# A change to a kernel

A Trainium2 kernel in raw Bass. Each change is traced through the code before it is run; then its result is given, and at the end why.

## The inputs

From the reference program:

~~~python
kernel_name = 'mk_adj_ffn_d4_adj_r2_64be09'
~~~

The reference program's inputs, by name, type and shape:

~~~text
x: float32 [128, 128, 128]
adj: float32 [128, 128, 128]
L0_gnn_W: float32 [128, 128]
L0_gnn_b: float32 [128]
L0_gnn_alpha: float32 []
L0_ffn_Wg: float32 [128, 8]
L0_ffn_bg: float32 [8]
L0_ffn_bias: float32 [8]
L0_ffn_W1: float32 [8, 128, 256]
L0_ffn_b1: float32 [8, 256]
L0_ffn_W2: float32 [8, 256, 128]
L0_ffn_b2: float32 [8, 128]
L1_gnn_W_rel: float32 [128, 128]
L1_gnn_b_rel: float32 [128]
L1_gnn_W_root: float32 [128, 128]
L1_gnn_ln_gamma: float32 [128]
L1_gnn_ln_beta: float32 [128]
L1_ffn_W1: float32 [128, 512]
L1_ffn_b1: float32 [512]
L1_ffn_Wg: float32 [512, 8]
L1_ffn_bg: float32 [8]
L1_ffn_Wd: float32 [8, 512, 128]
L1_ffn_bd: float32 [8, 128]
L2_gnn_gamma: float32 [128]
L2_gnn_beta: float32 [128]
L2_gnn_W_self: float32 [128, 128]
L2_gnn_W_neigh: float32 [128, 128]
L2_ffn_attention_mask: float32 [8, 1, 1, 2048]
L2_ffn_wr: float32 [128, 1]
L2_ffn_br: float32 [1]
L2_ffn_w1: float32 [128, 512]
L2_ffn_b1: float32 [512]
L2_ffn_w2: float32 [512, 128]
L2_ffn_b2: float32 [128]
L3_gnn_W1: float32 [5, 128, 256]
L3_gnn_b1: float32 [5, 256]
L3_gnn_W2: float32 [5, 256, 128]
L3_gnn_b2: float32 [5, 128]
L3_gnn_fusion_w: float32 [5]
L3_ffn_W_gat: float32 [128, 16]
L3_ffn_att_src: float32 [4, 4]
L3_ffn_att_dst: float32 [4, 4]
L3_ffn_b_gat: float32 [16]
L3_ffn_ln_gamma: float32 [16]
L3_ffn_ln_beta: float32 [16]
L3_ffn_W1: float32 [4, 128, 256]
L3_ffn_b1: float32 [4, 256]
L3_ffn_W2: float32 [4, 256, 128]
L3_ffn_b2: float32 [4, 128]
L3_ffn_edge_index: int32 [2, 524288]
~~~

## The kernel

This version passes the check below. Parts that the changes do not touch are left out, as marked.

~~~python
from contextlib import ExitStack
import concourse.bass as bass
import numpy as np
from concourse import mybir
F32, BF16 = mybir.dt.float32, mybir.dt.bfloat16
I32, U32 = mybir.dt.int32, mybir.dt.uint32
ALU, ACT, AX = mybir.AluOpType, mybir.ActivationFunctionType, mybir.AxisListType
P = 128
B, N, D = 128, 128, 128
NODES = B * N
EDGES = 524288
G = 4
NET_TURNS = B // G
NORMS = 10
HIDS, YS = 24, 16
# ... lines 16 to 25 left out
BIG, HUGE = 1e30, 3e38
# ... lines 27 to 48 stand in the diff
        ("L3_ffn_att_src", HE), ("L3_ffn_att_dst", HE), ("L3_ffn_b_gat", HE), ("L3_ffn_ln_gamma", HE),
# ... lines 50 to 61 left out
def build(nc, x_in, adj_in, adjT_in, edges, rows_in_dram, consts_in, expert_biases, mats, out):
# ... lines 63 to 69 stand in the diff
    carry_rows = nc.dram_tensor("carry_rows", (P, 2 * CARRY), F32).ap()
    with ExitStack() as ctx:
        def sb(name, shape, dt=F32, stack=ctx):
            return stack.enter_context(nc.sbuf_tensor(name, shape, dt))
        def bank(name, shape=(P, 512)):
            return ctx.enter_context(nc.psum_tensor(name, list(shape), F32))
        def sem(name):
            return ctx.enter_context(nc.semaphore(name))
        T = bank("T")
# ... lines 79 to 86 stand in the diff
        for name, n in CONSTS:
            const[name] = consts[:, at:at + n]
            at += n
        ident, iota, before, earlier, falling, cut_row = (
# ... lines 91 to 97 left out
        (wt0, wg0, w1_0, w2_0, w_rel, w_root, w1_1, wg1, wd_1, w_self, w_neigh, wr, w1_2, w2_2, w1_3, w2_3, w_gat,
         w1_4, w2_4, b1_0, b1_1, b1_2, b1_3, b1_4) = (mat[name] for name, _ in MATS)
        b2_0 = sb("b2_0", [G * 8, G * D])
# ... lines 101 to 108 stand in the diff
        eps = sb("eps", [P, 1])
        one = sb("one", [P, 1])
# ... lines 111 to 119 stand in the diff
        ZT, NBT, AGT = (sb(n, [P, G * N]) for n in ("ZT", "NBT", "AGT"))
# ... lines 121 to 140 left out
        bits = sb("bits", [P, CHUNK], I32)
        bitsf = bits[:, :].bitcast(F32)
        with ExitStack() as sorting:
            POS_t = sb("POS", [P, TILES], F32, sorting)
            VAL_t = sb("VAL", [P, TILES], F32, sorting)
# ... lines 146 to 163 stand in the diff
        owner_row = sb("owner_row", [P, ROW])
        end_place, end_part = sb("end_place", [P, P], I32), sb("end_part", [P, P], I32)
# ... lines 166 to 182 left out
# ... lines 183 to 189 stand in the diff
        vector_ticks, variance_ready, deviation_ready, vector_steps = (
            sem(n) for n in ("vector_ticks", "variance_ready", "deviation_ready", "vector_steps"))
        outputs_ready, outputs_used, adj_loaded, adj_rows_used = (
            sem(n) for n in ("outputs_ready", "outputs_used", "adj_loaded", "adj_rows_used"))
        degrees_ready, degree_roots_ready, x_loaded, results_stored = (
            sem(n) for n in ("degrees_ready", "degree_roots_ready", "x_loaded", "results_stored"))
# ... lines 196 to 213 left out
        pre_ready, softplus_steps, joint_mixed_ready, joint_mixed_copied = (
            sem(n) for n in ("pre_ready", "softplus_steps", "joint_mixed_ready", "joint_mixed_copied"))
        joint_hidden_ready, joint_hidden_done, joint_values_ready, joint_values_copied = (
            sem(n) for n in ("joint_hidden_ready", "joint_hidden_done", "joint_values_ready", "joint_values_copied"))
        joints_stacked, joints_ready, edges_loaded, loops_made = (
# ... lines 219 to 258 stand in the diff
            link(ins)
            eng.sem_inc(vector_ticks, 1)
# ... lines 261 to 278 left out
        def vector_network(eng, t, slot):
            count = [0]
            def link(ins):
                ins.then_inc(vector_steps, 1)
                count[0] += 1
                eng.wait_ge(vector_steps, t * NET_STEPS + count[0])
# ... lines 285 to 429 left out
            for k, name in enumerate(("L3_ffn_att_src", "L3_ffn_att_dst")):
# ... lines 431 to 434 left out
                    link(ins)
# ... lines 436 to 442 stand in the diff
            def evacuate(k, dst):
                eng.wait_ge(turned, t * 8 + k)
                eng.activation(dst[:, :], T[:, :], ACT.Copy).then_inc(turned_copied, 1)
            def hidden(n, func, bias):
                eng.wait_ge(hidden_ready, t * HIDS + n + 1)
                eng.activation(HT[:, n % 4, :], HP[n % 2][:, :], func, bias=bias).then_inc(hidden_done, 1)
            def gate_columns(k):
                eng.wait_ge(gates_turned, t * 2 + k)
                eng.activation(CT[:, :], T[0:G * 8, 0:P], ACT.Copy).then_inc(gate_columns_ready, 1)
            eng.wait_ge(degrees_ready, t + 1)
# ... lines 453 to 480 stand in the diff
            evacuate(6, NBT)
# ... lines 482 to 485 left out
            eng.wait_ge(softplus_steps, t * 2 + 1)
# ... lines 487 to 496 stand in the diff
            eng.wait_ge(joint_mixed_ready, t + 1)
            eng.activation(UT[:, :], T[:, 0:GROUPS * GJ], ACT.Copy).then_inc(joint_mixed_copied, 1)
# ... lines 499 to 509 left out
        def tensor_network(eng, t, slot):
# ... lines 511 to 517 left out
            def hidden(n, w, src):
                if n >= 2:
                    eng.wait_ge(hidden_done, t * HIDS + n - 1)
                eng.matmul(HP[n % 2][:, :], w, src[:, :], start=True, stop=True).then_inc(hidden_ready, 1)
# ... lines 522 to 645 left out
        def hold(eng, sem, value, ticks):
            eng.wait_ge(sem, value)
            eng.sem_inc(ticks, 1)
# ... lines 649 to 659 left out
        def sync_network(eng, t, more=True):
            if more:
                hold(eng, adj_rows_used, t + 1, sync_ticks)
                load_adj(eng, t + 1)
                hold(eng, x_used, t + 1, sync_ticks)
                load_x(eng, t + 1)
                hold(eng, mixed2_ready, t + 1, sync_ticks)
                load_adjT(eng, t + 1)
            hold(eng, joints_ready, t + 1, sync_ticks)
            for g in range(G):
                eng.dma_start(ZS[g * JOINTS:(g + 1) * JOINTS, :], Z[0:JOINTS, g, :]).then_inc(joints_stacked, 16)
            if more:
                hold(eng, joint_degrees_ready, t + 1, sync_ticks)
                load_blocks(eng, t + 1)
            hold(eng, fused_ready, t + 1, sync_ticks)
            for g in range(G):
                eng.dma_start(FB[:, g, :], F[g * JOINTS:(g + 1) * JOINTS, :]).then_inc(fused_back, 16)
            hold(eng, table_ready, t + 1, sync_ticks)
            eng.dma_start(table[bass.ds(t * G * N, G * N), :].rearrange("(g n) c -> n g c", g=G),
                          TAB[:, :, :]).then_inc(results_stored, 16)
# ... lines 680 to 686 stand in the diff
            link(eng.tensor_copy(VAL.bitcast(I32)[:, 0:LOOPS], loop_ids[:, :]))
            for c in range(0, TILES, CHUNK):
                cs = slice(c, c + CHUNK)
                link(eng.tensor_scalar(bits[:, :], POS.bitcast(I32)[:, cs], 7, None, ALU.logical_shift_right))
                link(eng.tensor_copy(high[:, cs], bits[:, :]))
                link(eng.tensor_scalar(bits[:, :], POS.bitcast(I32)[:, cs], 127, None, ALU.bitwise_and))
# ... lines 693 to 701 stand in the diff
        def vector_count(eng, t):
            for u in range(UNROLL):
                b = u % 2
                eng.wait_ge(pairs_counted, t * UNROLL + max(u - 1, 0) + FREE)
                onehot_of(eng, OH[:, b, :, :], digit, t * (4 * UNROLL) + 4 * u)
                onehot_of(eng, OH2[:, b, :, :], high, t * (4 * UNROLL) + 4 * u).then_inc(pairs_ready, 1)
        def tensor_count(eng, t):
            for u in range(UNROLL):
                b = u % 2
                eng.wait_ge(pairs_ready, t * UNROLL + u + 1)
                for k in range(4):
                    ins = eng.matmul(T[:, 0:P], OH[:, b, :, k], OH2[:, b, :, k], start=False, stop=False,
                                     skip_group_check=True)
                ins.then_inc(pairs_counted, 1)
        def vector_bases(eng, link):
# ... lines 717 to 821 stand in the diff
                link(eng.tensor_tensor(begun[:, :, :], first_place[:, :].unsqueeze(1).broadcast_to([P, OWN, P]), cuts,
# ... lines 823 to 902 left out
        def vector_scan_turn(eng, t, more=True):
            count = [0]
            def link(ins):
                ins.then_inc(scan_steps, 1)
                count[0] += 1
                eng.wait_ge(scan_steps, t * SCAN_STEPS + count[0] + 2)
# ... lines 909 to 919 left out
        def pool_gather(eng, t):
            for h in range(2):
                hold(eng, sources_ready, t * 2 + h + 1, pool_ticks)
                hold(eng, states_ready, t * 2 + h + FREE, pool_ticks)
                for j in range(SPAN):
                    eng.indirect_dma_start(rows_in[:, h, j * ROW:(j + 1) * ROW], None, table,
                                           bass.IndirectOffsetOnAxis(source[:, h, j:j + 1].bitcast(U32), 0),
                                           bounds_check=NODES - 1, oob_is_err=False).then_inc(gathered[h], 16)
        def load_indices(eng, t, h):
            eng.dma_start(indices[:, h, :], order_rows[:, bass.ds((t * 2 + h) * SPAN, SPAN)]).then_inc(indices_loaded[h], 16)
        def sync_scan(eng, t, more=True):
# ... lines 931 to 985 left out
            def link(ins):
                ins.then_inc(tail_steps, 1)
                count[0] += 1
                eng.wait_ge(tail_steps, t * TAIL_STEPS + count[0])
# ... lines 990 to 1080 left out
        def tensor_tail(eng, t):
            def hidden(n):
                if n >= 2:
                    eng.wait_ge(tail_hidden_done, t * 8 + n - 1 + FREE)
                eng.matmul(HP[n % 2][:, :], w1_4[:, n * D:(n + 1) * D], ZT[:, :], start=True, stop=True)\
                    .then_inc(tail_hidden_ready, 1)
# ... lines 1087 to 1114 left out
        def sync_tail(eng, t, more=True):
# ... lines 1116 to 1121 left out
            eng.dma_start(out[bass.ds(t * G, G)].rearrange("g n d -> n g d"), XIN[:, :, :]).then_inc(out_stored, 16)
        def pool_setup(eng):
# ... lines 1124 to 1131 stand in the diff
                .then_inc(edges_loaded, 16)
            eng.dma_start(VAL.bitcast(I32)[:, LOOPS:TILES], edges[0].rearrange("(p c) -> p c", p=P))\
# ... lines 1134 to 1137 left out
            for name, _ in MATS:
                eng.dma_start(mat[name][:, :], mats[name]).then_inc(weights_loaded, 16)
            eng.wait_ge(cleared, 1)
            for tile, bias, n in ((b2_0, 0, 8), (b2_1, 1, 8), (b2_4, 2, EXPERTS)):
                for g in range(G):
                    eng.dma_start(tile[g * n:(g + 1) * n, g * D:(g + 1) * D], expert_biases[bias])\
# ... lines 1144 to 1151 stand in the diff
            eng.memset(b2_0[:, :], 0.0)
# ... lines 1153 to 1161 stand in the diff
            eng.memset(eps[:, :], EPS)
# ... lines 1163 to 1169 stand in the diff
            eng.tensor_scalar(share[:, :], fusion, share_sum[:, 0:1], None, ALU.subtract).then_inc(fusion_shifted, 1)
# ... lines 1171 to 1175 left out
# ... lines 1176 to 1212 stand in the diff
                sync_scan(sp, t)
# ... lines 1214 to 1216 left out
            sp.wait_ge(carry_ready, 1)
            sp.dma_start(carry_rows, carry_out[:, :]).then_inc(carry_stored, 16)
# ... lines 1219 to 1221 left out
            sp.wait_ge(out_stored, NET_TURNS * 16 + FREE)
# ... lines 1223 to 1238 stand in the diff
                                    bounds_check=NODES - 1, oob_is_err=False).then_inc(owner_row_loaded, 16)
            with pool.Fori(0, SCAN_TURNS) as t:
                pool_gather(pool, t)
            for h in range(2):
                pool.wait_ge(states_stored[h], SCAN_TURNS * 16 + FREE)
            pool.wait_ge(carry_stored, 16)
            with pool.Fori(0, NET_TURNS) as t:
                pool_tail(pool, t)
        @block.scalar
# ... lines 1248 to 1256 stand in the diff
            act.activation(chain[:, 0, :], chain[:, 0, :], ACT.Exp)
            act.activation(chain[:, 2, :], chain[:, 2, :], ACT.Exp).then_inc(chain_exps_ready, 1)
# ... lines 1259 to 1261 left out
        def _(dve):
            chain_count = [0]
            def link(ins):
                ins.then_inc(vector_links, 1)
                chain_count[0] += 1
                dve.wait_ge(vector_links, chain_count[0])
            def first_link(ins, n=[0]):
# ... lines 1269 to 1288 stand in the diff
            with dve.Fori(0, SCAN_TURNS - 1) as t:
# ... lines 1290 to 1295 left out
        def _(pe):
            pe.wait_ge(bf_consts_ready, 1)
# ... lines 1298 to 1300 left out
            pe.matmul(T[:, 0:P], zeros_b[:, :], zeros_b[:, :], start=False, stop=True,
# ... lines 1302 to 1309 stand in the diff
            with pe.Fori(0, NET_TURNS) as t:
                tensor_tail(pe, t)
def kernel(**inputs):
# ... lines 1313 to 1342 left out
    tables = {
        "ident": np.eye(P, dtype=np.float32), "iota": np.tile(np.arange(P, dtype=np.float32), (P, 1)),
        "before": lower.T, "earlier": lower, "falling": np.tile(np.arange(8, 0, -1, dtype=np.float32), (P, 1)),
# ... lines 1346 to 1363 left out
~~~

## The check

Each version is built for the chip and then run in the instruction-level simulator with its race detector on. The run must end, and the outputs must be finite and agree with the reference within bounds. A version can fail by a data race, a semaphore race, a deadlock, NaN or inf, wrong values, a read of memory that it has not written, or a refusal by the build. The simulator fills memory that was never written with NaN and refuses most reads of bytes that still belong to an earlier tile.

## Change 1, to the kernel above

~~~diff
--- before.py
+++ after.py
@@ -27,22 +27,20 @@
 LOOPS = NODES // P
 TILES = LOOPS + EDGES // P
 PLACES = TILES * P
-BLOCKS = TILES // P
 WIDTH = PLACES // P
 CHUNK = TILES // 4
 UNROLL = 4
 TURNS = TILES // (4 * UNROLL)
 SCATTERS = TILES // 32
-LOOP_BIT = 1 << 21
-EMPTY = 1 << 22
 FAR = 1 << 20
 SPAN = 64
 SCAN_TURNS = WIDTH // (2 * SPAN)
 OWN = 32
+TILES_FREE = 8
 FREE = 1
 SLOTS = 22
 RANK_NETS = TURNS // SLOTS
-NET_STEPS, RANK_STEPS, SCAN_STEPS, TAIL_STEPS = 95, 5, 30, 39
+NET_STEPS, RANK_STEPS, SCAN_STEPS, TAIL_STEPS = 95, 2, 30, 39
 ROWS = [("L0_gnn_b", D), ("L0_gnn_alpha", 1), ("L0_ffn_bg", 8), ("L0_ffn_bias", 8), ("L1_gnn_ln_gamma", D),
         ("L1_gnn_ln_beta", D), ("L1_gnn_b_rel", D), ("L1_ffn_bg", 8), ("L2_gnn_gamma", D), ("L2_gnn_beta", D),
         ("L2_ffn_br", 1), ("L2_ffn_b2", D), ("L3_gnn_b2", GROUPS * D), ("L3_gnn_fusion_w", GROUPS),
@@ -63,7 +61,6 @@
     table = nc.dram_tensor("table", (NODES, ROW), F32).ap()
     x_mid = nc.dram_tensor("x_mid", (NET_TURNS, P, G * D), F32).ap()
     zT_mid = nc.dram_tensor("zT_mid", (NET_TURNS, P, G * D), F32).ap()
-    by_low = nc.dram_tensor("by_low", (PLACES, 1), F32).ap()
     order = nc.dram_tensor("order", (PLACES, 1), I32).ap()
     order_rows = order.rearrange("(p c) o -> p (c o)", p=P)
     state_rows = nc.dram_tensor("state_rows", (P, WIDTH * ROW), F32).ap()
@@ -79,8 +76,8 @@
         HP = [bank(f"HP{i}") for i in range(2)]
         Y = [bank(f"Y{i}", (P, 4, D)) for i in range(2)]
         T4 = T[:, :].rearrange("p (g d) -> p g d", g=4)
-        RP = [bank(f"RP{i}") for i in range(2)]
-        RT = bank("RT", (P, 4, P))
+        KEYS, LOOK, NEXT = bank("KEYS"), bank("LOOK"), bank("NEXT", (P, P))
+        TURNED = LOOK[:, 0:2 * P].bitcast(BF16)
         consts = sb("consts", [P, CONST_TOTAL])
         at = 0
         const = {}
@@ -101,8 +98,7 @@
         b2_1 = sb("b2_1", [G * 8, G * D])
         b2_4 = sb("b2_4", [G * EXPERTS, G * D])
         wr_wide = sb("wr_wide", [P, P])
-        before_b = sb("before_b", [P, P], BF16)
-        ones_b = sb("ones_b", [P, P], BF16)
+        ident_b, ident128_b = sb("ident_b", [P, P], BF16), sb("ident128_b", [P, P], BF16)
         zeros_b = sb("zeros_b", [P, P], BF16)
         ones = sb("ones", [P, P])
         zeros = sb("zeros", [P, P])
@@ -111,9 +107,9 @@
         gate_bias0 = sb("gate_bias0", [P, 8])
         share = sb("share", [P, GROUPS])
         share_sum = sb("share_sum", [P, 1])
-        count, countT = sb("count", [P, P]), sb("countT", [P, P])
+        count = sb("count", [P, P])
         totals = sb("totals", [P, P])
-        base_low, base_high = sb("base_low", [P, P]), sb("base_high", [P, P])
+        base_high = sb("base_high", [P, P])
         first_place, last_place = sb("first_place", [P, P]), sb("last_place", [P, P])
         XIN, A, AT, X, Z, H, XS, NB, R, W, SP = (
             sb(n, [P, G, D]) for n in ("XIN", "A", "AT", "X", "Z", "H", "XS", "NB", "R", "W", "SP"))
@@ -146,18 +142,17 @@
             POS, VAL = POS_t[:, :], VAL_t[:, :]
             digit = sb("digit", [P, TILES], BF16, sorting)
             high = sb("high", [P, TILES], BF16, sorting)
-            bits2 = sb("bits2", [P, CHUNK], I32, sorting)
             loop_ids = sb("loop_ids", [P, LOOPS], I32, sorting)
             OH = sb("OH", [P, 2, P, 4], BF16, sorting)
             OH2 = sb("OH2", [P, 2, P, 4], BF16, sorting)
             iota4 = sb("iota4", [P, P, 4], BF16, sorting)
-            picked = sb("picked", [P, 4, P], F32, sorting)
-            places = sb("places", [P, 4, P], F32, sorting)
-            run = sb("run", [P, 2, P], F32, sorting)
-            place16 = sb("place16", [P, 16], F32, sorting)
-            skip16 = sb("skip16", [P, 16], F32, sorting)
+            OHT = sb("OHT", [P, 4 * P], F32, sorting)
+            picked = sb("picked", [P, 8, P], F32, sorting)
+            next_place = sb("next_place", [P, 2, P], F32, sorting)
+            place16, equal16, skip16, key16 = (sb(n, [P, 16], F32, sorting)
+                                               for n in ("place16", "equal16", "skip16", "key16"))
             stage_place = sb("stage_place", [P, 2, 16], I32, sorting)
-            stage_value = sb("stage_value", [P, 2, 16], F32, sorting)
+            stage_value = sb("stage_value", [P, 2, 16], I32, sorting)
         begun = sb("begun", [P, OWN, P], BF16)
         begun_sum = sb("begun_sum", [P, P])
         owner = sb("owner", [P, 1], I32)
@@ -183,7 +178,7 @@
         denominator = sb("denominator", [P, G, HEADS])
         agg = sb("agg", [P, G, HE])
         tail_gate = sb("tail_gate", [P, G, EXPERTS])
-        scattered = [sem(f"scattered{i}") for i in range(4)]
+        scattered = [sem(f"scattered{i}") for i in range(2)]
         indices_loaded = [sem(f"indices_loaded{i}") for i in range(2)]
         gathered = [sem(f"gathered{i}") for i in range(2)]
         states_stored = [sem(f"states_stored{i}") for i in range(2)]
@@ -219,40 +214,39 @@
             sem(n) for n in ("joints_stacked", "joints_ready", "edges_loaded", "loops_made"))
         pairs_counted, pairs_ready, counts_ready, count_copied = (
             sem(n) for n in ("pairs_counted", "pairs_ready", "counts_ready", "count_copied"))
-        sums_ready, count_turned, count_turn_copied, rank_steps = (
-            sem(n) for n in ("sums_ready", "count_turned", "count_turn_copied", "rank_steps"))
-        onehots_ready, prefixes_ready, totals_ready, ranks_taken = (
-            sem(n) for n in ("onehots_ready", "prefixes_ready", "totals_ready", "ranks_taken"))
-        places_ready, staged, blocks_turned_copied, sorted_loaded = (
-            sem(n) for n in ("places_ready", "staged", "blocks_turned_copied", "sorted_loaded"))
-        blocks_turned, begun_ready, owner_ready, owner_written = (
-            sem(n) for n in ("blocks_turned", "begun_ready", "owner_ready", "owner_written"))
-        ends_ready, owner_row_loaded, states_ready, sources_ready = (
-            sem(n) for n in ("ends_ready", "owner_row_loaded", "states_ready", "sources_ready"))
-        exponents_ready, exps_ready, scan_steps, chain_in_ready = (
-            sem(n) for n in ("exponents_ready", "exps_ready", "scan_steps", "chain_in_ready"))
-        chain_turned, chain_exponents_ready, chain_exps_ready, chain_ready = (
-            sem(n) for n in ("chain_turned", "chain_exponents_ready", "chain_exps_ready", "chain_ready"))
-        chain_back, carry_ready, node_rows_used, tail_staged = (
-            sem(n) for n in ("chain_back", "carry_ready", "node_rows_used", "tail_staged"))
-        node_rows_loaded, tail_steps, node_exponents_ready, node_exps_ready = (
-            sem(n) for n in ("node_rows_loaded", "tail_steps", "node_exponents_ready", "node_exps_ready"))
-        agg_variance_ready, agg_deviation_ready, tail_gap_ready, tail_gap_exp_ready = (
-            sem(n) for n in ("agg_variance_ready", "agg_deviation_ready", "tail_gap_ready", "tail_gap_exp_ready"))
-        tail_gate_ready, tail_x_loaded, tail_outputs_ready, tail_outputs_used = (
-            sem(n) for n in ("tail_gate_ready", "tail_x_loaded", "tail_outputs_ready", "tail_outputs_used"))
-        tail_bias_ready, out_stored, out_ready, tail_hidden_ready = (
-            sem(n) for n in ("tail_bias_ready", "out_stored", "out_ready", "tail_hidden_ready"))
-        tail_hidden_done, tail_gates_turned, tail_gate_columns_ready, tail_z_loaded = (
-            sem(n) for n in ("tail_hidden_done", "tail_gates_turned", "tail_gate_columns_ready", "tail_z_loaded"))
-        free, consts_loaded, weights_loaded, cleared = (
-            sem(n) for n in ("free", "consts_loaded", "weights_loaded", "cleared"))
+        sums_ready, places_begun, rank_steps, tile_counted = (
+            sem(n) for n in ("sums_ready", "places_begun", "rank_steps", "tile_counted"))
+        ranks_taken, onehots_ready, keys_ready, equals_taken = (
+            sem(n) for n in ("ranks_taken", "onehots_ready", "keys_ready", "equals_taken"))
+        lookups_ready, places_ready, onehots_turned, turned_onehots_copied = (
+            sem(n) for n in ("lookups_ready", "places_ready", "onehots_turned", "turned_onehots_copied"))
+        next_copied, staged, begun_ready, owner_ready = (
+            sem(n) for n in ("next_copied", "staged", "begun_ready", "owner_ready"))
+        owner_written, ends_ready, owner_row_loaded, states_ready = (
+            sem(n) for n in ("owner_written", "ends_ready", "owner_row_loaded", "states_ready"))
+        sources_ready, exponents_ready, exps_ready, scan_steps = (
+            sem(n) for n in ("sources_ready", "exponents_ready", "exps_ready", "scan_steps"))
+        chain_in_ready, chain_turned, chain_exponents_ready, chain_exps_ready = (
+            sem(n) for n in ("chain_in_ready", "chain_turned", "chain_exponents_ready", "chain_exps_ready"))
+        chain_ready, chain_back, carry_ready, node_rows_used = (
+            sem(n) for n in ("chain_ready", "chain_back", "carry_ready", "node_rows_used"))
+        tail_staged, node_rows_loaded, tail_steps, node_exponents_ready = (
+            sem(n) for n in ("tail_staged", "node_rows_loaded", "tail_steps", "node_exponents_ready"))
+        node_exps_ready, agg_variance_ready, agg_deviation_ready, tail_gap_ready = (
+            sem(n) for n in ("node_exps_ready", "agg_variance_ready", "agg_deviation_ready", "tail_gap_ready"))
+        tail_gap_exp_ready, tail_gate_ready, tail_x_loaded, tail_outputs_ready = (
+            sem(n) for n in ("tail_gap_exp_ready", "tail_gate_ready", "tail_x_loaded", "tail_outputs_ready"))
+        tail_outputs_used, tail_bias_ready, out_stored, out_ready = (
+            sem(n) for n in ("tail_outputs_used", "tail_bias_ready", "out_stored", "out_ready"))
+        tail_hidden_ready, tail_hidden_done, tail_gates_turned, tail_gate_columns_ready = (
+            sem(n) for n in ("tail_hidden_ready", "tail_hidden_done", "tail_gates_turned", "tail_gate_columns_ready"))
+        tail_z_loaded, consts_loaded, weights_loaded, cleared = (
+            sem(n) for n in ("tail_z_loaded", "consts_loaded", "weights_loaded", "cleared"))
         places_blanked, bf_consts_ready, fusion_shifted, fusion_exp_ready = (
             sem(n) for n in ("places_blanked", "bf_consts_ready", "fusion_shifted", "fusion_exp_ready"))
-        weights_ready0, carry_stored, done, vector_links = (
-            sem(n) for n in ("weights_ready0", "carry_stored", "done", "vector_links"))
-        sync_ticks, pool_ticks = (
-            sem(n) for n in ("sync_ticks", "pool_ticks"))
+        weights_ready0, carry_stored, vector_links, sync_ticks = (
+            sem(n) for n in ("weights_ready0", "carry_stored", "vector_links", "sync_ticks"))
+        pool_ticks = sem("pool_ticks")
         def vector_norms(eng, t, src, dst, k, link, last_signal=None):
             for g in range(G):
                 ins = eng.bn_stats(stats[:, g, :], src[:, g, :])
@@ -436,7 +430,7 @@
                 else:
                     ins.then_inc(table_ready, 1)
             assert count[0] == NET_STEPS, count[0]
-        def scalar_network(eng, t):
+        def scalar_network(eng, t, slot):
             def root(k):
                 eng.wait_ge(variance_ready, t * NORMS + k)
                 eng.activation(deviation[:, :], moments[:, :, 1], ACT.Sqrt, bias=eps[:, 0:1]).then_inc(deviation_ready, 1)
@@ -453,28 +447,42 @@
             eng.activation(degree_root[:, :], degree[:, :], ACT.Sqrt).then_inc(degree_roots_ready, 1)
             root(1)
             evacuate(1, ZT)
+            slot()
             root(2)
             evacuate(2, ZT)
-            for n in range(4):
+            for n in range(2):
+                hidden(n, ACT.Relu, b1_0[:, n:n + 1])
+            slot()
+            for n in range(2, 4):
                 hidden(n, ACT.Relu, b1_0[:, n:n + 1])
             eng.wait_ge(gate_gap_ready, t + 1)
             eng.activation(gap_exp[:, :], top[:, 1, :], ACT.Exp).then_inc(gate_exp_ready, 1)
-            for n in range(4, 16):
-                eng.wait_ge(outputs_ready, t * YS + n // 2 - 1)
-                hidden(n, ACT.Relu, b1_0[:, n:n + 1])
+            slot()
+            for e in range(1, 8):
+                if e < 7:
+                    for n in (2 * e + 2, 2 * e + 3):
+                        eng.wait_ge(outputs_ready, t * YS + n // 2 - 1)
+                        hidden(n, ACT.Relu, b1_0[:, n:n + 1])
+                slot()
             gate_columns(1)
             root(3)
             root(4)
             evacuate(3, ZT)
             eng.wait_ge(mixed1_ready, t + 1)
             eng.activation(AGT[:, :], Y[0][:, :, :].rearrange("p g n -> p (g n)"), ACT.Copy).then_inc(mixed1_copied, 1)
+            slot()
             root(5)
             evacuate(4, ZT)
             for n in range(4):
                 hidden(16 + n, ACT.Gelu, b1_1[:, n:n + 1])
+            slot()
             eng.wait_ge(shifted_ready, t + 1)
             eng.activation(probs[:, :, :], logits[:, :, :], ACT.Exp).then_inc(probs_ready, 1)
+            slot()
+            slot()
             gate_columns(2)
+            for e in range(2, 8):
+                slot()
             root(6)
             root(7)
             evacuate(5, ZT)
@@ -487,10 +495,12 @@
             eng.activation(soft, soft, ACT.Exp, scale=-1.0).then_inc(softplus_steps, 1)
             eng.wait_ge(softplus_steps, t * 2 + 2)
             eng.activation(soft, soft, ACT.Ln, bias=one[:, 0:1]).then_inc(softplus_ready, 1)
+            slot()
             root(8)
             evacuate(7, ZT)
             for n in range(4):
                 hidden(20 + n, ACT.Gelu_apprx_tanh, b1_2[:, n:n + 1])
+            slot()
             root(9)
             eng.wait_ge(joint_degrees_ready, t + 1)
             eng.activation(root5[:, :], deg5[:, :], ACT.Sqrt).then_inc(joint_roots_ready, 1)
@@ -680,7 +690,7 @@
             eng.dma_start(x_mid[bass.ds(t, 1)].rearrange("t p c -> p (t c)"),
                           X[:, :, :].rearrange("p g d -> p (g d)")).then_inc(results_stored, 16)
             eng.dma_start(zT_mid[bass.ds(t, 1)].rearrange("t p c -> p (t c)"), ZT[:, :]).then_inc(results_stored, 16)
-        def vector_prepare_low(eng, link):
+        def vector_prepare(eng, link):
             eng.wait_ge(edges_loaded, 32)
             eng.wait_ge(loops_made, 1)
             link(eng.tensor_copy(POS.bitcast(I32)[:, 0:LOOPS], loop_ids[:, :]))
@@ -693,9 +703,9 @@
                 link(eng.tensor_copy(digit[:, cs], bits[:, :]))
                 link(eng.tensor_scalar(bitsf, high[:, cs], 127.5, 128.0, ALU.is_gt, ALU.mult))
                 link(eng.tensor_tensor(digit[:, cs], digit[:, cs], bitsf, ALU.add))
-                link(eng.tensor_scalar(bitsf, VAL.bitcast(I32)[:, cs], float(NODES - 1), None, ALU.min))
-                link(eng.scalar_tensor_tensor(VAL[:, cs], high[:, cs], float(NODES), bitsf, ALU.mult, ALU.add))
-            link(eng.tensor_scalar(VAL[:, 0:LOOPS], VAL[:, 0:LOOPS], float(LOOP_BIT), None, ALU.add))
+            link(eng.tensor_scalar(VAL.bitcast(I32)[:, :], VAL.bitcast(I32)[:, :], NODES - 1, None, ALU.min))
+            link(eng.tensor_scalar(VAL.bitcast(I32)[:, :], VAL.bitcast(I32)[:, :], NODES - 1, None, ALU.bitwise_and))
+            link(eng.tensor_scalar(VAL.bitcast(I32)[:, 0:LOOPS], VAL.bitcast(I32)[:, 0:LOOPS], NODES, None, ALU.add))
         def onehot_of(eng, out, digits, column):
             return eng.tensor_tensor(out, iota4[:, :, :], digits[:, bass.ds(column, 4)].unsqueeze(1).broadcast_to([P, P, 4]),
                                      ALU.is_equal)
@@ -717,105 +727,102 @@
             eng.wait_ge(counts_ready, 1)
             eng.tensor_copy(count[:, :], T[:, 0:P]).then_inc(count_copied, 1)
             eng.wait_ge(sums_ready, 1)
-            for bank, base in ((Y[0], base_low), (Y[1], base_high)):
-                total = bank[:, 0, :]
-                link(eng.tensor_copy(totals[:, :], total))
-                link(eng.tensor_tensor_scan(base[:, :], totals[:, :], zeros[:, :], 0.0, ALU.add, ALU.add))
-                link(eng.tensor_tensor(base[:, :], base[:, :], totals[:, :], ALU.subtract))
+            link(eng.tensor_copy(totals[:, :], Y[1][:, 0, :]))
+            link(eng.tensor_tensor_scan(base_high[:, :], totals[:, :], zeros[:, :], 0.0, ALU.add, ALU.add))
+            link(eng.tensor_tensor(base_high[:, :], base_high[:, :], totals[:, :], ALU.subtract))
             link(eng.tensor_tensor(first_place[:, :], Y[0][:, 1, :], base_high[:, :], ALU.add))
             link(eng.tensor_tensor(last_place[:, :], first_place[:, :], count[:, :], ALU.add))
             link(eng.tensor_scalar(last_place[:, :], last_place[:, :], -1.0, None, ALU.add))
+            eng.tensor_copy(next_place[:, 0, :], first_place[:, :]).then_inc(places_begun, 1)
+            eng.wait_ge(places_begun, 1)
         def tensor_bases(eng):
             eng.wait_ge(count_copied, 1)
-            eng.transpose(T[:, 0:P], count[:, :], ident[:, :]).then_inc(count_turned, 1)
-            eng.wait_ge(count_turn_copied, 1)
-            eng.matmul(Y[0][:, 0, :], ones[:, :], countT[:, :], start=True, stop=True)
             eng.matmul(Y[1][:, 0, :], ones[:, :], count[:, :], start=True, stop=True)
             eng.matmul(Y[0][:, 1, :], before[:, :], count[:, :], start=True, stop=True).then_inc(sums_ready, 1)
-        def vector_rank(eng, t, s):
+            eng.wait_ge(places_begun, 1)
+            eng.matmul(NEXT[:, :], ident[:, :], first_place[:, :], start=True, stop=False, skip_group_check=True)
+        def vector_rank(eng, t):
             q = t * UNROLL
+            here = bass.ds(t * (4 * UNROLL), 4 * UNROLL)
             steps = [0]
             def link(ins):
                 ins.then_inc(rank_steps, 1)
                 steps[0] += 1
                 eng.wait_ge(rank_steps, t * RANK_STEPS + steps[0])
             def build(u):
-                onehot_of(eng, OH[:, u % 2, :, :], digit, (t - s * TURNS) * (4 * UNROLL) + 4 * u)\
-                    .then_inc(onehots_ready, 1)
+                eng.wait_ge(tile_counted, 4 * (q + u) + (TILES_FREE - 4))
+                if u >= 2:
+                    eng.wait_ge(ranks_taken, q + (u - 1 + FREE))
+                onehot_of(eng, OH[:, u % 2, :, :], digit, t * (4 * UNROLL) + 4 * u)
+                onehot_of(eng, OH2[:, u % 2, :, :], high, t * (4 * UNROLL) + 4 * u).then_inc(onehots_ready, 1)
             build(0)
+            eng.tensor_scalar(skip16[:, :], digit[:, here], 127.5, float(FAR), ALU.is_gt, ALU.mult)
+            link(eng.scalar_tensor_tensor(key16[:, :], high[:, here], float(P), digit[:, here], ALU.mult, ALU.add))
             for u in range(UNROLL):
                 if u + 1 < UNROLL:
                     build(u + 1)
-                eng.wait_ge(prefixes_ready, q + u + 1)
-                link(eng.tensor_tensor(places[:, :, :], RP[u % 2][:, :].rearrange("p (k d) -> p k d", k=4),
-                                       run[:, u % 2, :].unsqueeze(1).broadcast_to([P, 4, P]), ALU.add))
+                eng.wait_ge(keys_ready, q + u + 1)
                 for k in range(4):
-                    eng.tensor_tensor_reduce(picked[:, k, :], places[:, k, :], OH[:, u % 2, :, k], 1.0, 0.0, ALU.mult,
-                                             ALU.add, place16[:, 4 * u + k:4 * u + k + 1])
-                eng.wait_ge(totals_ready, q + u + 1)
-                eng.tensor_tensor(run[:, (u + 1) % 2, :], run[:, u % 2, :], RT[:, u % 2, :], ALU.add)\
-                    .then_inc(ranks_taken, 1)
-                eng.wait_ge(ranks_taken, q + u + 1)
-            here = bass.ds((t - s * TURNS) * (4 * UNROLL), 4 * UNROLL)
-            link(eng.tensor_scalar(skip16[:, :], digit[:, here], 127.5, float(FAR), ALU.is_gt, ALU.mult))
+                    ins = eng.scalar_tensor_tensor(picked[:, k, :], KEYS[:, k * P:(k + 1) * P],
+                                                   key16[:, 4 * u + k:4 * u + k + 1], earlier[:, :], ALU.is_equal,
+                                                   ALU.mult, accum_out=equal16[:, 4 * u + k:4 * u + k + 1])
+                ins.then_inc(equals_taken, 1)
+                eng.wait_ge(lookups_ready, q + u + 1)
+                for k in range(4):
+                    ins = eng.tensor_tensor_reduce(picked[:, 4 + k, :], LOOK[:, k * P:(k + 1) * P], OH2[:, u % 2, :, k], 1.0,
+                                                   0.0, ALU.mult, ALU.add, place16[:, 4 * u + k:4 * u + k + 1])
+                ins.then_inc(ranks_taken, 1)
+            eng.wait_ge(ranks_taken, q + (UNROLL + FREE))
+            link(eng.tensor_tensor(place16[:, :], place16[:, :], equal16[:, :], ALU.add))
             eng.tensor_tensor(POS.bitcast(I32)[:, here], place16[:, :], skip16[:, :], ALU.add).then_inc(places_ready, 1)
             assert steps[0] == RANK_STEPS, steps[0]
         def tensor_rank(eng, t):
             q = t * UNROLL
             for u in range(UNROLL):
                 b = u % 2
-                prefix, total = RP[b], RT[:, b, :]
                 eng.wait_ge(onehots_ready, q + u + 1)
-                if u >= 2:
-                    eng.wait_ge(ranks_taken, q + u - 1)
-                eng.matmul(prefix[:, :].rearrange("p (k d) -> p k d", k=4), before_b[:, :],
-                           OH[:, b, :, :].rearrange("p d k -> p k d"), start=True, stop=False)
-                for k in range(3):
-                    later = OH[:, b, :, k].unsqueeze(1).broadcast_to([P, 3 - k, P])
-                    ins = eng.matmul(prefix[:, (k + 1) * P:].rearrange("p (k d) -> p k d", d=P), ones_b[:, :], later,
-                                     start=False, stop=(k == 2))
-                ins.then_inc(prefixes_ready, 1)
-                if u >= 1:
-                    eng.wait_ge(ranks_taken, q + u)
+                eng.wait_ge(equals_taken, q + u + FREE)
                 for k in range(4):
-                    ins = eng.matmul(total, ones_b[:, :], OH[:, b, :, k], start=(k == 0), stop=(k == 3))
-                ins.then_inc(totals_ready, 1)
-        def pool_scatter(eng, t, s, target, dt):
+                    column = bass.ds(t * (4 * UNROLL) + (4 * u + k), 1)
+                    eng.matmul(KEYS[:, k * P:(k + 1) * P], digit[:, column].broadcast_to([P, P]), ident_b[:, :],
+                               start=True, stop=False)
+                    ins = eng.matmul(KEYS[:, k * P:(k + 1) * P], high[:, column].broadcast_to([P, P]), ident128_b[:, :],
+                                     start=False, stop=True)
+                ins.then_inc(keys_ready, 1)
+                eng.wait_ge(ranks_taken, q + u + FREE)
+                for k in range(4):
+                    ins = eng.transpose(TURNED[:, k * P:(k + 1) * P], OH[:, b, :, k], ident_b[:, :])
+                ins.then_inc(onehots_turned, 1)
+                eng.wait_ge(turned_onehots_copied, q + u + 1)
+                for k in range(4):
+                    eng.wait_ge(next_copied, 4 * (q + u) + (k + FREE))
+                    ins = eng.matmul(LOOK[:, k * P:(k + 1) * P], OHT[:, k * P:(k + 1) * P], next_place[:, k % 2, :],
+                                     start=True, stop=True)
+                    if k == 3:
+                        ins.then_inc(lookups_ready, 1)
+                    eng.matmul(NEXT[:, :], OH[:, b, :, k], OH2[:, b, :, k], start=False, stop=False,
+                               skip_group_check=True).then_inc(tile_counted, 1)
+        def scalar_rank(eng, t):
+            q = t * UNROLL
+            for u in range(UNROLL):
+                eng.wait_ge(onehots_turned, q + u + 1)
+                eng.activation(OHT[:, :], TURNED[:, :], ACT.Copy).then_inc(turned_onehots_copied, 1)
+                for k in range(4):
+                    eng.wait_ge(tile_counted, 4 * (q + u) + (k + 1 + TILES_FREE))
+                    eng.activation(next_place[:, (k + 1) % 2, :], NEXT[:, :], ACT.Copy).then_inc(next_copied, 1)
+        def pool_scatter(eng, t):
             for half in range(2):
                 here = bass.ds(t * 32 + 16 * half, 16)
-                hold(eng, places_ready, t * 2 + half + 1 + s * TURNS, pool_ticks)
+                hold(eng, places_ready, t * 2 + half + 1, pool_ticks)
                 if not (isinstance(t, int) and t == 0):
-                    hold(eng, scattered[2 * s + half], t * 256, pool_ticks)
+                    hold(eng, scattered[half], t * 256, pool_ticks)
                 eng.tensor_copy(stage_place[:, half, :], POS.bitcast(I32)[:, here])
-                eng.tensor_copy(stage_value[:, half, :].bitcast(I32), VAL.bitcast(I32)[:, here]).then_inc(staged, 1)
-                hold(eng, staged, t * 2 + half + 1 + s * TURNS, pool_ticks)
+                eng.tensor_copy(stage_value[:, half, :], VAL.bitcast(I32)[:, here]).then_inc(staged, 1)
+                hold(eng, staged, t * 2 + half + 1, pool_ticks)
                 for j in range(16):
-                    eng.indirect_dma_start(target, bass.IndirectOffsetOnAxis(stage_place[:, half, j:j + 1].bitcast(U32), 0),
-                                           stage_value[:, half, j:j + 1].bitcast(dt), None,
-                                           bounds_check=PLACES - 1, oob_is_err=False)\
-                        .then_inc(scattered[2 * s + half], 16)
-        def vector_prepare_high(eng, link):
-            eng.wait_ge(blocks_turned_copied, BLOCKS)
-            for c in range(0, TILES, CHUNK):
-                cs = slice(c, c + CHUNK)
-                link(eng.tensor_copy(bits[:, :], VAL[:, cs]))
-                link(eng.tensor_scalar(bits2[:, :], bits[:, :], 14, 127, ALU.logical_shift_right, ALU.bitwise_and))
-                link(eng.tensor_copy(digit[:, cs], bits2[:, :]))
-                link(eng.tensor_scalar(high[:, cs], VAL[:, cs], EMPTY - 0.5, 128.0, ALU.is_gt, ALU.mult))
-                link(eng.tensor_tensor(digit[:, cs], digit[:, cs], high[:, cs], ALU.add))
-                link(eng.tensor_scalar(bits[:, :], bits[:, :], NODES - 1, None, ALU.bitwise_and))
-                link(eng.tensor_scalar(VAL[:, cs], VAL[:, cs], LOOP_BIT - 0.5, float(NODES), ALU.is_gt, ALU.mult))
-                link(eng.tensor_tensor(VAL.bitcast(I32)[:, cs], VAL[:, cs], bits[:, :], ALU.add))
-        def tensor_turn_blocks(eng):
-            eng.wait_ge(sorted_loaded, 16)
-            for c in range(BLOCKS):
-                if c >= 2:
-                    eng.wait_ge(blocks_turned_copied, c - 1)
-                eng.transpose(RP[c % 2][:, 0:P], POS[:, c * P:(c + 1) * P], ident[:, :]).then_inc(blocks_turned, 1)
-        def scalar_turn_blocks(eng):
-            for c in range(BLOCKS):
-                eng.wait_ge(blocks_turned, c + 1)
-                eng.activation(VAL[:, c * P:(c + 1) * P], RP[c % 2][:, 0:P], ACT.Copy).then_inc(blocks_turned_copied, 1)
+                    eng.indirect_dma_start(order, bass.IndirectOffsetOnAxis(stage_place[:, half, j:j + 1].bitcast(U32), 0),
+                                           stage_value[:, half, j:j + 1], None,
+                                           bounds_check=PLACES - 1, oob_is_err=False).then_inc(scattered[half], 16)
         def vector_owner(eng, link):
             for c in range(0, P, OWN):
                 cuts = cut_row[:, c:c + OWN].unsqueeze(2).broadcast_to([P, OWN, P])
@@ -1124,8 +1131,10 @@
             eng.iota(loop_ids[:, :], [[P, LOOPS]], base=0, channel_multiplier=1).then_inc(loops_made, 1)
         def sync_setup(eng):
             for free in (pairs_counted, results_stored, states_ready, *states_stored, node_rows_used,
-                         tail_outputs_used, tail_hidden_done, out_stored, out_ready):
+                         tail_outputs_used, tail_hidden_done, out_stored, out_ready, next_copied, equals_taken,
+                         ranks_taken):
                 eng.sem_inc(free, FREE)
+            eng.sem_inc(tile_counted, TILES_FREE)
             eng.dma_start(consts[:, :], consts_in).then_inc(consts_loaded, 16)
             eng.dma_start(row_tile[:, :], rows_in_dram.partition_broadcast(P)).then_inc(consts_loaded, 16)
             eng.dma_start(POS.bitcast(I32)[:, LOOPS:TILES], edges[1].rearrange("(p c) -> p c", p=P))\
@@ -1144,8 +1153,6 @@
                         .then_inc(weights_loaded, 16)
             load_blocks(eng, 0)
             for c in range(4):
-                eng.dma_start(by_low.rearrange("(p c) o -> p (c o)", p=P)[:, c * CHUNK:(c + 1) * CHUNK],
-                              bits2[:, :].bitcast(F32)).then_inc(places_blanked, 16)
                 eng.dma_start(order_rows[:, c * CHUNK:(c + 1) * CHUNK], high[:, 0:2 * CHUNK].bitcast(I32))\
                     .then_inc(places_blanked, 16)
         def vector_setup(eng, link):
@@ -1153,9 +1160,7 @@
             eng.memset(b2_1[:, :], 0.0)
             eng.memset(b2_4[:, :], 0.0)
             eng.memset(ABIN[:, :], 0.0)
-            eng.memset(high[:, :], 0.0)
-            eng.memset(bits2[:, :].bitcast(F32), float(EMPTY)).then_inc(cleared, 1)
-            eng.memset(ones_b[:, :], 1.0)
+            eng.memset(high[:, :], 0.0).then_inc(cleared, 1)
             eng.memset(zeros_b[:, :], 0.0)
             eng.memset(ones[:, :], 1.0)
             eng.memset(zeros[:, :], 0.0)
@@ -1163,7 +1168,8 @@
             link(eng.memset(one[:, :], 1.0))
             eng.wait_ge(consts_loaded, 32)
             link(eng.tensor_copy(iota4[:, :, :], iota[:, :].unsqueeze(2).broadcast_to([P, P, 4])))
-            eng.tensor_copy(before_b[:, :], before).then_inc(bf_consts_ready, 1)
+            eng.tensor_copy(ident_b[:, :], ident)
+            eng.tensor_scalar(ident128_b[:, :], ident, float(P), None, ALU.mult).then_inc(bf_consts_ready, 1)
             link(eng.tensor_tensor(gate_bias0[:, :], row("L0_ffn_bg"), row("L0_ffn_bias"), ALU.add))
             fusion = row("L3_gnn_fusion_w")
             link(eng.tensor_reduce(share_sum[:, :], fusion, AX.X, ALU.max))
@@ -1176,37 +1182,25 @@
             eng.wait_ge(weights_loaded, 16 * (len(MATS) + 3 * G))
             eng.tensor_copy(wr_wide[:, :], wr[:, 0:1].broadcast_to([P, P])).then_inc(weights_ready0, 1)
         block = ctx.enter_context(nc.Block())
-        HALF = NET_TURNS // 2
-        PASS2 = NET_TURNS // 2
-        def over_network(eng, body, before_second):
+        def over_network(eng, body, rank):
+            def slots_of(t):
+                taken = [0]
+                def slot():
+                    if taken[0] < SLOTS:
+                        rank(t * SLOTS + taken[0])
+                        taken[0] += 1
+                return slot
             with eng.Fori(0, RANK_NETS) as t:
-                body(t, 0)
-            with eng.Fori(RANK_NETS, PASS2) as t:
-                body(t, None)
-            before_second()
-            with eng.Fori(PASS2, PASS2 + RANK_NETS) as t:
-                body(t, 1)
-            with eng.Fori(PASS2 + RANK_NETS, NET_TURNS - 1) as t:
-                body(t, None)
-            body(NET_TURNS - 1, None)
-        def slots_of(t, s, rank):
-            taken = [0]
-            def slot():
-                if s is not None and taken[0] < SLOTS:
-                    rank((t - s * PASS2) * SLOTS + (taken[0] + s * TURNS))
-                    taken[0] += 1
-            return slot
+                body(t, slots_of(t))
+            with eng.Fori(RANK_NETS, NET_TURNS - 1) as t:
+                body(t, lambda: None)
+            body(NET_TURNS - 1, lambda: None)
         @block.sync
         def _(sp):
-            def load_sorted():
-                for half in range(2):
-                    sp.wait_ge(scattered[half], SCATTERS * 256)
-                sp.dma_start(POS.rearrange("p (c j) -> p c j", j=P),
-                             by_low.rearrange("(c p j) o -> p c (j o)", p=P, j=P)).then_inc(sorted_loaded, 16)
             sync_setup(sp)
-            over_network(sp, lambda t, s: sync_network(sp, t, more=not isinstance(t, int)), load_sorted)
+            over_network(sp, lambda t, slot: sync_network(sp, t, more=not isinstance(t, int)), None)
             for half in range(2):
-                sp.wait_ge(scattered[2 + half], SCATTERS * 256)
+                sp.wait_ge(scattered[half], SCATTERS * 256)
             load_indices(sp, 0, 0)
             load_indices(sp, 0, 1)
             with sp.Fori(0, SCAN_TURNS - 1) as t:
@@ -1223,16 +1217,13 @@
             sp.wait_ge(results_stored, NET_TURNS * 48 + FREE)
             for h in range(2):
                 sp.wait_ge(states_stored[h], SCAN_TURNS * 16 + FREE)
-            for done in scattered:
-                sp.wait_ge(done, SCATTERS * 256)
         @block.gpsimd
         def _(pool):
             pool_setup(pool)
-            pool.wait_ge(places_blanked, 128)
-            for s, (target, dt) in enumerate(((by_low, F32), (order, I32))):
-                pool_scatter(pool, 0, s, target, dt)
-                with pool.Fori(1, SCATTERS) as t:
-                    pool_scatter(pool, t, s, target, dt)
+            pool.wait_ge(places_blanked, 64)
+            pool_scatter(pool, 0)
+            with pool.Fori(1, SCATTERS) as t:
+                pool_scatter(pool, t)
             pool.wait_ge(owner_written, 1)
             pool.wait_ge(results_stored, NET_TURNS * 48 + FREE)
             pool.indirect_dma_start(owner_row[:, :], None, table, bass.IndirectOffsetOnAxis(owner[:, :].bitcast(U32), 0),
@@ -1248,9 +1239,7 @@
         def _(act):
             act.wait_ge(fusion_shifted, 1)
             act.activation(share[:, :], share[:, :], ACT.Exp).then_inc(fusion_exp_ready, 1)
-            act.wait_ge(count_turned, 1)
-            act.activation(countT[:, :], T[:, 0:P], ACT.Copy).then_inc(count_turn_copied, 1)
-            over_network(act, lambda t, s: scalar_network(act, t), lambda: scalar_turn_blocks(act))
+            over_network(act, lambda t, slot: scalar_network(act, t, slot), lambda n: scalar_rank(act, n))
             with act.Fori(0, SCAN_TURNS) as t:
                 scalar_scan(act, t)
             act.wait_ge(chain_exponents_ready, 1)
@@ -1269,20 +1258,15 @@
                 ins.then_inc(scan_steps, 1)
                 n[0] += 1
                 dve.wait_ge(scan_steps, n[0])
-            def prepare_second():
-                vector_prepare_high(dve, link)
-                link(dve.tensor_copy(run[:, 0, :], base_high[:, :]))
             vector_setup(dve, link)
-            dve.wait_ge(places_blanked, 128)
-            vector_prepare_low(dve, link)
+            dve.wait_ge(places_blanked, 64)
+            vector_prepare(dve, link)
             with dve.Fori(0, TURNS) as t:
                 vector_count(dve, t)
             vector_bases(dve, link)
-            link(dve.tensor_copy(run[:, 0, :], base_low[:, :]))
-            over_network(dve, lambda t, s: vector_network(dve, t, slots_of(t, s, lambda n: vector_rank(dve, n, s))),
-                         prepare_second)
+            over_network(dve, lambda t, slot: vector_network(dve, t, slot), lambda n: vector_rank(dve, n))
             for half in range(2):
-                dve.wait_ge(scattered[2 + half], SCATTERS * 256)
+                dve.wait_ge(scattered[half], SCATTERS * 256)
             vector_owner(dve, link)
             vector_scan_start(dve, link)
             vector_sources(dve, 0, 0, first_link)
@@ -1302,8 +1286,8 @@
                       skip_group_check=True).then_inc(counts_ready, 1)
             tensor_bases(pe)
             pe.wait_ge(weights_ready0, 1)
-            over_network(pe, lambda t, s: tensor_network(pe, t, slots_of(t, s, lambda n: tensor_rank(pe, n))),
-                         lambda: tensor_turn_blocks(pe))
+            over_network(pe, lambda t, slot: tensor_network(pe, t, slot), lambda n: tensor_rank(pe, n))
+            pe.matmul(NEXT[:, :], zeros_b[:, :], zeros_b[:, :], start=False, stop=True, skip_group_check=True)
             pe.wait_ge(begun_ready, 1)
             pe.matmul(T[:, 0:1], begun_sum[:, :], ones[:, 0:1], start=True, stop=True).then_inc(owner_ready, 1)
             tensor_chain(pe)
~~~

### Trace

1. The diff in order.
   - Constants: `BLOCKS`, `LOOP_BIT` and `EMPTY` go, `TILES_FREE = 8` comes in, `RANK_STEPS` is 2.
   - DRAM: `by_low` goes.
   - PSUM: `RP`, `RP`, `RT` become `KEYS`, `LOOK`, `NEXT`. `TURNED` is a bf16 view of the first half of `LOOK`.
   - SBUF: `ident_b`, `ident128_b`, `OHT`, `next_place`, `equal16`, `key16` are new. `bits2`, `places`, `run`, `countT`, `base_low`, `before_b`, `ones_b` go.
   - Semaphores are regrouped; `scattered` has 2.
   - `scalar_network` gains slots. Prepare, bases, the two rank bodies and `pool_scatter` are rewritten for one sort pass, and `scalar_rank` is new.
   - Setup has new `FREE` increments and 64 for `places_blanked`; the drivers use one loop pair.

2. Space. PSUM holds `T`, two `HP`, two `Y`, `KEYS`, `LOOK`: seven full banks, plus `NEXT` at 512 bytes. Eight banks suffice. In SBUF per partition, `OHT` adds 2048, `picked` 2048 and `next_place` 1024, while `bits2` returns 4224, `places` 2048 and `run` 1024. The total does not grow.

3. Trip counts. `LOOPS` = 128, `TILES` = 128 + 4096 = 4224, `TURNS` = 4224/16 = 264, `RANK_NETS` = 264/22 = 12 exactly. Scalar slots: 1 after `evacuate(1, ZT)`, 2 and 3 around the hiddens, 7 in the `e` loop (10), one after `mixed1_copied` (11), one after the Gelu hiddens (12), two after `probs` (14), six in `range(2, 8)` (20), then 21 and 22. That is 22. The slots of the tensor and vector bodies are in left-out lines, so the interleaving with ACT's positions cannot be checked there.

4. Is the single-pass place right? `count[m, n]` counts digit m, high n. `before` sums the lower digits, `base_high` the lower highs, so `first_place` is the start of key 128·high + digit. `NEXT` starts as `ident` times `first_place` and adds one-hot products per tile. `LOOK` for tile k is `OHT` transposed times `next_place`, taken before tile k is added, and `OH2` picks the high. `equal16` counts equal keys under the `earlier` mask, the transpose of `before`. The sum is a unique place.

5. Do empty entries disturb it? They have high ≥ 128 and digit ≥ 128, so their key is at least 16512, while valid keys stop at 16383. Their `OH` row is zero, and `skip16` adds 1048576, above `PLACES` - 1 = 540671, so the bounds check drops them. bf16 holds 0 to 255 exactly, and 128 in `ident128_b`. Values stay exact in fp32.

6. `VAL`. Minimum with 16383, AND with 16383, then loops gain 16384: the same final word as the old two-stage decoding. The immediates for `min` and `add` are now Python ints on int32 data; how the builder encodes them is not printed. The values are below 2^24, so the fp32 arithmetic is exact.

7. Can `NEXT` be overwritten while ACT reads it? Value of `next_copied` after j copies is 1 + j. Tile g,k waits `4 * (q + u) + (k + FREE)`. First tile: 1, met by the setup increment, and `places_begun` orders `next_place[:, 0, :]`. Tile 1 waits for 2, so copy 0 has finished before both the look-up and the next `NEXT` matmul. Tile 4 waits for 5, four copies. Final tile 4223 waits for 4224, i.e. 4223 copies. ACT waits for 9 on `tile_counted` at tile 0: 8 plus one. It writes half `(k + 1) % 2`, last read by look-up k-1, earlier on PE, where the Trainium skill's TensorE page says matmuls complete in program order. Closed both ways.

8. `NEXT` is read while its accumulation group stays open. The PSUM page allows a synchronised read of a partial sum. The group sits in its own bank, so no other `start=True` clears its bits.

9. `LOOK` and `TURNED` share a bank. Transposes wait `ranks_taken` at q+u+1, so DVE has finished group g-1. ACT copies after `onehots_turned`; PE waits `turned_onehots_copied` before the fp32 look-ups. DVE reads only after `lookups_ready`, placed on the look-up of k = 3. The transposes have dense pairs at aligned starts and bf16 in and out, which is legal. `KEYS` is rewritten only after `equals_taken` at q+u+1: group 0 needs 1, group 1 needs 2. Each `KEYS` pair is closed before the next `start=True` clears the bank's bits, so its sum is safe.

10. One-hot buffers. `build(u)` waits `tile_counted` at 4g+4. g=0: 4 and g=1: 8, both by setup's 8; g=2: 12, four tiles counted, so group 0 has left `OH[0]`. For `OH2`, u=2 waits `ranks_taken` q+2, one group done, plus the initial one. For u=0,1 the preceding turn ended at `q + (UNROLL + FREE)` = 5 for t=0. Last turn q=1052: 1057. No early increments meet these waits: PE cannot count before DVE builds.

11. DVE-local reuse. `picked[:, 0:4]` of u=3 follows `keys_ready`, which PE gives after the equals of u=2; `picked[:, 4:8]` follows `lookups_ready`, given after the ranks of u=2. `key16` is linked before use, and `place16` is read after the final `ranks_taken` wait. Two links match `RANK_STEPS`. Does `skip16` of the next turn collide with the last `POS` addition still reading it? It is a later write on the same strict FIFO behind two one-hot instructions; the network's links normally stand between too, in left-out lines. Only write-after-read, so weak.

12. Deadlock inside a slot: DVE needs keys, PE needs DVE's one-hots and ACT's copy, ACT needs PE's transposes. None asks for a later item of another. Across slots ACT's positions match the visible hiddens, with `hidden(2e+2)` and `hidden(2e+3)` before slot e.

13. Setup and tail. Blanking is 4 DMAs, 64 counts, from zeroed `high`. `bf_consts_ready` comes after both identity casts. The sort buffers are reused only after 116 further network turns and both `scattered` waits at 132·256 = 33792, which order the last ACT copy and PE matmul. `places_ready` rises once per 16 columns, matching `t * 2 + half + 1`. Operands: the broadcast stationary has step 0 in the free dimension only; `scalar_tensor_tensor` has one PSUM tensor.

14. Weighing. Nothing traced fails. The riskiest new access is ACT's read of `NEXT` amid accumulation, closed by `eng.wait_ge(next_copied, 4 * (q + u) + (k + FREE))`. The remaining doubts are the hidden slot positions and the builder's treatment of `accum_out` and int immediates. The forecast is a pass.

Verdict before the run: it passes the check (chance of passing: 75 in 100).

### Result

The version passed the check.

## Why change 1 passed

A near version failed with a data race:

~~~text
RaceCondition: Single-core race (core 0)
WRITE(OH2) without proper synchronization with prior op READ(OH2) which is DVE instruction #2201, but this WRITE is only synchronized with DVE instructions through #2194.
Prior Instruction I-4149 : DVE TENSOR_TENSOR_REDUCE wait:S[lookups_ready]>=R[DVE_tmp_4126] out=[dt.float32@picked_set+512:[[1024, 128], [1, 128]], dt.float32@place16_set:[[16, 128], [1, 1]]] in=[dt.float32@LOOK_set:[[512, 128], [1, 128]], dt.bfloat16@OH2_set:[[1024, 128], [4, 128]], 0, 1] isa_opcode=174 verify=True op_name=TENSOR_TENSOR_REDUCE rd1_en=True subdim=0 shape=CustomDveShape.TTSS imm2=0.0 row=1 perf_max=0 stateful=False 
[cut]
~~~

From that version to this one (the hunks that bear on the fault; 3 others are left out):

~~~diff
--- before.py
+++ after.py
@@ -77,6 +77,6 @@
         Y = [bank(f"Y{i}", (P, 4, D)) for i in range(2)]
         T4 = T[:, :].rearrange("p (g d) -> p g d", g=4)
-        KEYS, LOOK, counter = bank("KEYS"), bank("LOOK"), bank("counter")
-        NEXT, TURNED = counter[:, 0:P], counter[:, P:3 * P].bitcast(BF16)
+        KEYS, LOOK, NEXT = bank("KEYS"), bank("LOOK"), bank("NEXT", (P, P))
+        TURNED = LOOK[:, 0:2 * P].bitcast(BF16)
         consts = sb("consts", [P, CONST_TOTAL])
         at = 0
@@ -752,4 +752,6 @@
             def build(u):
                 eng.wait_ge(tile_counted, 4 * (q + u) + (TILES_FREE - 4))
+                if u >= 2:
+                    eng.wait_ge(ranks_taken, q + (u - 1 + FREE))
                 onehot_of(eng, OH[:, u % 2, :, :], digit, t * (4 * UNROLL) + 4 * u)
                 onehot_of(eng, OH2[:, u % 2, :, :], high, t * (4 * UNROLL) + 4 * u).then_inc(onehots_ready, 1)
@@ -771,5 +773,5 @@
                                                    0.0, ALU.mult, ALU.add, place16[:, 4 * u + k:4 * u + k + 1])
                 ins.then_inc(ranks_taken, 1)
-            eng.wait_ge(ranks_taken, q + UNROLL)
+            eng.wait_ge(ranks_taken, q + (UNROLL + FREE))
             link(eng.tensor_tensor(place16[:, :], place16[:, :], equal16[:, :], ALU.add))
             eng.tensor_tensor(POS.bitcast(I32)[:, here], place16[:, :], skip16[:, :], ALU.add).then_inc(places_ready, 1)
@@ -780,8 +782,4 @@
                 b = u % 2
                 eng.wait_ge(onehots_ready, q + u + 1)
-                eng.wait_ge(next_copied, 4 * (q + u) + FREE)
-                for k in range(4):
-                    ins = eng.transpose(TURNED[:, k * P:(k + 1) * P], OH[:, b, :, k], ident_b[:, :])
-                ins.then_inc(onehots_turned, 1)
                 eng.wait_ge(equals_taken, q + u + FREE)
                 for k in range(4):
@@ -792,6 +790,9 @@
                                      start=False, stop=True)
                 ins.then_inc(keys_ready, 1)
+                eng.wait_ge(ranks_taken, q + u + FREE)
+                for k in range(4):
+                    ins = eng.transpose(TURNED[:, k * P:(k + 1) * P], OH[:, b, :, k], ident_b[:, :])
+                ins.then_inc(onehots_turned, 1)
                 eng.wait_ge(turned_onehots_copied, q + u + 1)
-                eng.wait_ge(ranks_taken, q + u + FREE)
                 for k in range(4):
                     eng.wait_ge(next_copied, 4 * (q + u) + (k + FREE))
~~~

The tightest place is DVE reusing `OH2[:, u % 2]` in `build(u)`. `tile_counted` shows only that PE has finished its one-hot matmuls; DVE's own rank reductions also read `OH2`.

The near version lacked `eng.wait_ge(ranks_taken, q + (u - 1 + FREE))`. Its message names the DVE reduction into `picked_set+512` and `place16_set` with no offset, reading `OH2_set` with no offset: group u=0, k=0. The unsynchronized writer is likely `build(2)`, issued right after that group. DVE was synchronized only through #2194, short of #2201.

Here `build(2)` waits for 2: setup's 1 plus group 0. `build(3)` waits for 3. The turn's closing wait `q + (UNROLL + FREE)` covers all four groups before `place16` is read and before the next turn's builds. The old `q + UNROLL` was met after three groups, leaving u=3 uncovered (not run separately).

The rule comes from the message and the VectorE page: DVE order or its DRAIN does not replace a completion wait. That page measures read-after-write; the write-after-read rule here is the checker's.

The near version also put `NEXT` and `TURNED` in one bank. The PSUM page says a 2-byte transpose clears the bank's bits, which would break the count on a chip (not run). Here `NEXT` has its own bank.

The trace in hindsight. Step 10 decided it: it counts `ranks_taken` for `OH2` correctly, and steps 8 and 9 place the open group and the transposes in separate banks.

Step 13 is false twice. "after 116 further network turns": `NET_TURNS` is 128/4 = 32 and `RANK_NETS` 12, so 20 remain. Both scattered waits, "which order the last ACT copy and PE matmul", do not: the final `NEXT` matmul and copy follow `lookups_ready`; the later network handshakes likely order them.

Steps 3 and 12 rest on left-out slot positions, step 11 on left-out lines for `skip16`. Step 11's "Only write-after-read, so weak" is false reasoning: the near version failed on a write-after-read between DVE instructions, so a wait or an explicit drain in the left-out lines has to clear `skip16`. The pass settles the doubts on slots, `accum_out` and int immediates for this build and simulator only.

To carry over. When one engine rebuilds a double buffer that both it and another engine read, check a completion wait for each reader, its own reads included, and subtract the setup increment from every threshold.
